# A change to a kernel

A Trainium2 kernel in raw Bass. Each change is traced through the code before it is run; then its result is given, and at the end why.

## The inputs

From the reference program:

~~~python
kernel_name = 'mk_adj_preln_d2_adj_r2_5b7474'
_drawn_inputs = setup_inputs
def setup_inputs(seed: int=0):
    np.random.seed(seed)
    _w = jnp.asarray
    def _rec_inputs():
        import jax
        import jax.numpy as jnp
        _gk = jax.random.key(seed)
        x = -0.000929 + 1 * jax.random.normal(jax.random.fold_in(_gk, 1), (4096, 128), jnp.float32)
        _w = (1.0 + jnp.arange(4096, dtype=jnp.float32)) ** (-0.5)
        _w = _w / _w.mean()
        _pij = jnp.clip(0.000976562 * _w[:, None] * _w[None, :], 0.0, 1.0)
        _a = jax.random.uniform(jax.random.fold_in(_gk, 2), (4096, 4096)) < _pij
        adj = _a.astype(jnp.int32)
        return (x, adj)
    x, adj = _rec_inputs()
    def _L0_gnn_setup():
        import jax, jax.numpy as jnp
        import numpy as np
        NEG_INF = -9000000000000000.0
        ALPHA = 0.2
        key = jax.random.key(seed)
        k1, k2, k3, k4 = jax.random.split(key, 4)
        N, F_IN, H, D = (4096, 128, 4, 32)
        h = jax.random.normal(k1, (N, F_IN), dtype=jnp.float32)
        adj = jax.random.randint(k2, (N, N), 0, 2, dtype=jnp.int32)
        W = jax.random.normal(k3, (F_IN, H * D), dtype=jnp.float32) * (1.0 / np.sqrt(F_IN))
        a = jax.random.normal(k4, (1, H, 2 * D), dtype=jnp.float32)
        return {'h': h, 'adj': adj, 'W': W, 'a': a}
    _L0_gnn_all = _L0_gnn_setup()
    _L0_gnn_in = {k: v for k, v in _L0_gnn_all.items() if k in ('W', 'a')}
    del _L0_gnn_all
    def _L1_gnn_setup():
        import jax, jax.numpy as jnp
        import numpy as np
        from jax import lax
        N = 4096
        D = 128
        CHUNK = 128
        key = jax.random.key(seed)
        k1, k2 = jax.random.split(key)
        x = jax.random.normal(k1, (N, D), dtype=jnp.float32)
        adj = jax.random.randint(k2, (N, N), 0, 2, dtype=jnp.int32)
        return {'x': x, 'adj': adj}
    _L1_gnn_all = _L1_gnn_setup()
    _L1_gnn_in = {k: v for k, v in _L1_gnn_all.items() if k in ()}
    del _L1_gnn_all
    return {'x': x, 'adj': adj, 'L0_gnn_W': _L0_gnn_in['W'], 'L0_gnn_a': _L0_gnn_in['a']}
def setup_inputs(seed=0):
    import zlib
    import numpy as np
    out = dict(_drawn_inputs(seed))
    spreads = {}
    factors = {}
    for name, (base, spread) in spreads.items():
        noise = np.random.default_rng([zlib.crc32(name.encode()), seed]).standard_normal(out[name].shape)
        drawn = base * np.exp(spread * noise) if base else spread * noise
        out[name] = jnp.asarray(drawn.astype(out[name].dtype))
    for name, factor in factors.items():
        out[name] = (out[name] * factor).astype(out[name].dtype)
    return out
~~~

## The kernel

This version passes the check below. Parts that the changes do not touch are left out, as marked.

~~~python
import itertools
from contextlib import ExitStack
import concourse.bass as bass
from concourse import mybir
F32 = mybir.dt.float32
I32 = mybir.dt.int32
I16 = mybir.dt.int16
BF16 = mybir.dt.bfloat16
F16 = mybir.dt.float16
ALU = mybir.AluOpType
ACT = mybir.ActivationFunctionType
AX = mybir.AxisListType.X
# ... lines 13 to 17 left out
    def __init__(self, eng, sem, base=0):
        self.eng, self.sem, self.base, self.n = eng, sem, base, 0
# ... lines 20 to 23 left out
def general_path(nc, x, adj, W, a, out):
    N, D = x.shape
# ... lines 26 to 60 left out
                def sem(name):
                    return ctx.enter_context(nc.semaphore(f"{tag}_{name}"))
# ... lines 63 to 164 left out
                def sem(name):
                    return ctx.enter_context(nc.semaphore(f"g0_{name}"))
# ... lines 167 to 245 left out
                def sem(name):
                    return ctx.enter_context(nc.semaphore(f"g1_{name}"))
# ... lines 248 to 289 left out
def tile_rows(table, t0, t1):
    pieces = []
    for a, b, strided in ROW_GROUPS:
        lo, hi = max(a, t0), min(b, t1)
        if lo < hi:
            rows = table[a * P:b * P, :].rearrange("(p g) d -> p g d" if strided else "(g p) d -> p g d", p=P)
            pieces.append((slice(lo, hi), rows[:, lo - a:hi - a, :]))
# ... lines 297 to 359 left out
def edge_path(nc, x, adj, W, a, out, top, missed):
    N, D = x.shape
# ... lines 362 to 368 left out
    NV, NB, NBT = plan.n, plan.blocks, plan.nb
# ... lines 370 to 388 left out
    def edge_attention():
      with ExitStack() as ctx:
        def sbl(name, shape, dt=F32):
            return ctx.enter_context(nc.sbuf_tensor(name, shape, dt))
        def sem(name):
            return ctx.enter_context(nc.semaphore(name))
        U = max(len(b) for b in plan.batches)
        XW = max(len(b) * (plan.wide(k) + plan.third(k, H)) for k, b in enumerate(plan.batches))
        SK = max(sum(u[5] for u in b) * b[0][3] for b in plan.batches)
# ... lines 398 to 414 left out
        avg = sbl("avg", [P, P])
        maskk = sbl("maskk", [P, BITS], I32)
        qpos = sbl("qpos", [P, MAXB])
        rown = sbl("rown", [P, 1])
        X = sbl("X", [P, 2, XW])
        Xb = sbl("Xb", [P, 2, XW], BF16)
        s3 = sbl("s3", [P, 3, T, H], BF16)
        s3b = sbl("s3b", [P, U, H], BF16)
        wd = sbl("wd", [P, plan.word_room])
        wi = sbl("wi", [P, UK], I32)
        assert SIZE * P >= 2 * UK * BITS
        cand = near[:, :].bitcast(I32)[:, 0:UK * BITS]
        valid = sbl("valid", [P, 3, UK])
        mid = sbl("mid", [P, U])
        per_n = sbl("per_n", [P, U])
        part = sbl("part", [P, max(len(b) * b[0][4] for b in plan.batches)])
        place = sbl("place", [P, max(plan.size[k] * max(1, plan.steps(k)) for k in range(plan.nb))])
        slot_q = sbl("slot_q", [P, SIZE])
        eq = sbl("eq", [P, 2, SK], BF16)
        sq = sbl("sq", [P, RING, H])
        jq = sbl("jq", [P, 3, SIZE])
        e = sbl("e", [P, 24, H])
        SCANNED = max(plan.size[2:])
        HALO = 32
        LINE = P + 2 * HALO
        assert max(b[0][3] for b in plan.batches[2:]) <= HALO and SCANNED * H <= P
        ee = sbl("ee", [P, 2, SCANNED + 2, H])
        ends = sbl("ends", [P, 2, 2, SCANNED + 2, H], BF16)
        stops = sbl("stops", [SCANNED * H, 2, 2 * LINE], BF16)
        upto = sbl("upto", [SCANNED * H, LINE])
        mline = sbl("mline", [SCANNED * H, LINE])
        dq = sbl("dq", [P, RING, H])
        E2 = sbl("E2", [P, SK * H])
        em = sbl("em", [P, UK, H])
        prod = em[:, :, :].rearrange("p k h -> p (k h)")[:, 0:SK]
        wsel = sbl("wsel", [P, max(len(b) * b[0][3] for b in plan.batches if 8 * b[0][4] > b[0][3])])
        mv = sbl("mv", [P, 8, H])
        mrow = sbl("mrow", [P, U, H])
        mrem = sbl("mrem", [P, U, H])
        m3 = sbl("m3", [P, 2, U, 3, H], BF16)
        sums = sbl("sums", [P, T])
        high = sbl("high", [P, NB])
        totals = sbl("totals", [P, 4])
        none = sbl("none", [P, T])
        ag = sbl("ag", [P, 2, U, D + H])
        den = sbl("den", [P, U, H])
        hp = sbl("hp_f", [P, U, D])
        ex = sbl("ex", [P, U, D])
        dnone = sbl("dnone", [P, U, P], BF16)
        mwh = sbl("mwh", [P, D + H])
        mwh3 = sbl("mwh3", [P, 3, D + H], BF16)
        stats = sbl("stats", [P, 8, 6])
        agg = sbl("agg", [P, T, 2])
        veps = sbl("veps", [P, T])
        rstd = sbl("rstd", [P, T])
        half = sbl("half", [P, T])
        bias = sbl("bias", [P, T])
        wx = OQ[:, 12:14, :].rearrange("p a b -> p (a b)")[:, 0:WX]
        abc = OQ[:, 8:10, :].rearrange("p a b -> p (a b)")
        wa = OQ[:, 10:12, :].rearrange("p a b -> p (a b)").rearrange("p (h s d) -> p h s d", h=H, s=2)
        w_in, x_in = sem("w_in"), [sem(f"x_in{c}") for c in range(4)]
        adj_in = [sem(f"adj_in{b}") for b in range(NA)]
        packed, words_used, words_summed = sem("packed"), sem("words_used"), sem("words_summed")
        consts, pchain, chain = sem("consts"), sem("pchain"), sem("chain")
        packw_ready, wx_ready = sem("packw_ready"), sem("wx_ready")
        var0_ready, rstd0_ready, c0_ready = sem("var0_ready"), sem("rstd0_ready"), sem("c0_ready")
        tr0_done, hT_ready, mm0_done, whx_ready = sem("tr0_done"), sem("hT_ready"), sem("mm0_done"), sem("whx_ready")
        wh_stored, ident_ready, summed, c0_pool = sem("wh_stored"), sem("ident_ready"), sem("summed"), sem("c0_pool")
        mean_done, mean_ready, s_copied = sem("mean_done"), sem("mean_ready"), sem("s_copied")
        mean_split = sem("mean_split")
        x_ready, off_done, r_ready, xb_ready = sem("x_ready"), sem("off_done"), sem("r_ready"), sem("xb_ready")
        mid_ready, near_ready = sem("mid_ready"), sem("near_ready")
        none_ready, dnone_ready = sem("none_ready"), sem("dnone_ready")
        sel_read, sel_done, oqt_done, oq_ready, idx_ready = sem("sel_read"), sem("sel_done"), sem("oqt_done"), sem("oq_ready"), sem("idx_ready")
        gathered = [sem(f"gathered{b}") for b in range(2)]
        e2_ready, rowe_done, max_ready, mback_done = sem("e2_ready"), sem("rowe_done"), sem("max_ready"), sem("mback_done")
        lr_ready, lines_done, ends_ready, mline_ready, mline_done = (sem("lr_ready"), sem("lines_done"), sem("ends_ready"),
                                                                     sem("mline_ready"), sem("mline_done"))
        d_ready, p_ready, g_ready, agg_done = sem("d_ready"), sem("p_ready"), sem("g_ready"), sem("agg_done")
        ag_ready = sem("ag_ready")
        keep_ready, keep_turned, keep_copied, keep_stored, flags_in = (sem("keep_ready"), sem("keep_turned"), sem("keep_copied"),
                                                                       sem("keep_stored"), sem("flags_in"))
        hp_ready, ex_ready, var1_ready, rstd1_ready = sem("hp_ready"), sem("ex_ready"), sem("var1_ready"), sem("rstd1_ready")
        h1_ready, h1_stored = sem("h1_ready"), sem("h1_stored")
        above_mean, last_h1_ready = sem("above_mean"), sem("last_h1_ready")
        block = ctx.enter_context(nc.Block("edges0"))
        oq_n = [0]
        for k in range(NBT):
            oq_n.append(oq_n[-1] + -(-plan.size[k] // 8) + (k >= 2))
        gat_need, tot = [], [0, 0]
        for k in range(NBT):
            tot[k % 2] += 16 * plan.size[k]
            gat_need.append(tot[k % 2])
        NWH = sum(len(tile_rows(wh_table, t, t + 4)) for t in range(0, T, 4))
        POINTS = 4
        FLAGS = [(0, plan.block0[NBT - 2]), (plan.block0[NBT - 2], NB)]
        POOL_LN = T // 8 - 1
        NCONST = 1 + BITS + 8 + 1
        TAKE = [1, 4, 4, 3, 3, 4, 4, 4]
        TAKE += [T - 1 - sum(TAKE)]
        def taken(k, j):
            if k < 0:
                return plan.last[0] + 1
            part = (TAKE[k] * (j + 1) // POINTS if k else TAKE[0] if j >= 0 else 0) if k < len(TAKE) else 0
            tiles = sum(TAKE[:k]) + part
            return plan.last[min(tiles, T - 1)] + 1
        def words_done(k, j):
# ... lines 522 to 532 stand in the diff
        @block.sync
        def _(sp):
            sp.dma_start(wx[:, 0:D], W).then_inc(w_in, 16)
            sp.dma_start(abc[:, :], a.rearrange("o h k -> o (h k)").broadcast_to([P, 2 * D])).then_inc(w_in, 16)
            def load_adj(m):
                if m >= NA:
                    sp.wait_ge(packed, (m - NA) // 2 + 1)
                t, c = m // 2, (m % 2) * (N // 2)
                (_, rows), = tile_rows(adj, t, t + 1)
                sp.dma_start(adjt[:, m % NA, :], rows[:, 0, c:c + N // 2]).then_inc(adj_in[m % NA], 16)
            for c in range(4):
                for ts, rows in tile_rows(x, c * T // 4, (c + 1) * T // 4):
                    sp.dma_start(xs[:, ts, :], rows).then_inc(x_in[c], 16)
                if c in (1, 2):
                    load_adj(c - 1)
            for m in range(2, 2 * T):
                load_adj(m)
            sp.wait_ge(packed, T)
            line = keep_table.rearrange("(o n) e -> o (n e)", o=1)
            loads = 0
            for f, (lo, hi) in enumerate(FLAGS):
                sp.wait_ge(keep_copied, f + 1)
                sp.dma_start(keep_table[lo:hi, :], keepT[0:hi - lo, f, :]).then_inc(keep_stored, 16)
                sp.wait_ge(keep_stored, 16 * (f + 1))
                for c in range(lo, hi, 30):
                    d = min(c + 30, hi)
                    sp.dma_start(flags[:, c * P:d * P], line[:, c * P:d * P].broadcast_to([P, (d - c) * P])).then_inc(flags_in, 16)
                    loads += 1
            sp.wait_ge(flags_in, 16 * loads)
        @block.gpsimd
        def _(pool):
            ch = Chain(pool, pchain)
            ch.step(nc.gpsimd.memset(ident[:, :], 0.0))
            nc.gpsimd.affine_select(out=ident[:, :], in_=ident[:, :], compare_op=ALU.not_equal, fill=1.0,
                                    base=0, pattern=[[-1, P]], channel_multiplier=1).then_inc(ident_ready, 1)
            nc.gpsimd.memset(half[:, :], -0.5).then_inc(consts, 1)
            for k in range(BITS):
                nc.gpsimd.memset(maskk[:, k:k + 1], (1 << (9 + k)) + C - 1).then_inc(consts, 1)
            ch.step(nc.gpsimd.iota(cnum[:, :], pattern=[[1, C]], base=0, channel_multiplier=0,
                                   allow_small_or_imprecise_dtypes=True))
            nc.gpsimd.tensor_scalar(cnum[:, :], cnum[:, :], 2.0 ** -12, None, ALU.mult).then_inc(consts, 1)
            nc.gpsimd.memset(ones_b[:, :], 2.0 ** -13).then_inc(consts, 1)
            nc.gpsimd.iota(qpos[:, :], pattern=[[P, MAXB]], base=0, channel_multiplier=1,
                           allow_small_or_imprecise_dtypes=True).then_inc(consts, 1)
            nc.gpsimd.iota(iota[:, :], pattern=[[1, P]], base=1, channel_multiplier=0,
                           allow_small_or_imprecise_dtypes=True).then_inc(consts, 1)
            nc.gpsimd.iota(iota2[:, :], pattern=[[2, MAXB * P]], base=1, channel_multiplier=0,
                           allow_small_or_imprecise_dtypes=True).then_inc(consts, 1)
            nc.gpsimd.iota(slots[:, :], pattern=[[1, 32]], base=0, channel_multiplier=0,
                           allow_small_or_imprecise_dtypes=True).then_inc(consts, 1)
            nc.gpsimd.iota(rown[:, :], pattern=[[0, 1]], base=1, channel_multiplier=1,
                           allow_small_or_imprecise_dtypes=True).then_inc(consts, 1)
            nc.gpsimd.memset(avg[:, :], 1.0 / N).then_inc(consts, 1)
            ch.step(nc.gpsimd.memset(tri[:, :], 1.0))
            ch.step(nc.gpsimd.affine_select(out=tri[:, :], in_=tri[:, :], compare_op=ALU.is_ge, fill=0.0,
                                            base=0, pattern=[[1, P]], channel_multiplier=-1))
            nc.gpsimd.affine_select(out=tri[:, :], in_=tri[:, :], compare_op=ALU.not_equal, fill=0.5,
                                    base=0, pattern=[[1, P]], channel_multiplier=-1).then_inc(consts, 1)
            pool.wait_ge(consts, NCONST)
            for c in range(4):
                g = slice(c * T // 4, (c + 1) * T // 4)
                pool.wait_ge(var0_ready, c + 1)
                for t in range(c * T // 4, c * T // 4 + POOL_LN):
                    last = nc.gpsimd.tensor_scalar(hn[:, t, :], xs[:, t, :], agg[:, t, 0:1], 0.0, ALU.subtract, ALU.max)
                last.then_inc(c0_pool, 1)
                nc.gpsimd.tensor_tensor(rstd[:, g], veps[:, g], half[:, g], ALU.pow).then_inc(rstd0_ready, 1)
            for g in range(1, T // 4):
                pool.wait_ge(whx_ready, 4 * g + 4)
                nc.gpsimd.tensor_tensor(whsum, whx[:, 0:4, 0:D] if g == 1 else whsum, whx[:, 4 * g:4 * g + 4, 0:D], ALU.add
                                        ).then_inc(summed, 1)
                pool.wait_ge(summed, g)
            pool.wait_ge(wh_stored, 16 * NWH)
            for k in range(NBT + 3):
                for j in (1, 2) if k == 5 else (k - 3,) if k > 5 else ():
                    tl = plan.tiles(j)
                    pool.wait_ge(var1_ready, 2 * j)
                    g = slice(tl[0], tl[-1] + 1)
                    ch.step(nc.gpsimd.tensor_tensor(rstd[:, g], veps[:, g], half[:, g], ALU.pow))
                    nc.gpsimd.tensor_tensor(bias[:, g], bias[:, g], rstd[:, g], ALU.mult).then_inc(rstd1_ready, 1)
                if k < NBT:
# ... lines 613 to 623 left out
                        if b == 12 and k == NBT - 1:
                            pool.wait_ge(mline_done, k - 2)
                        pool.indirect_dma_start(G[:, plan.at[k] + b, :], None, wh_table,
                                                bass.IndirectOffsetOnAxis(ap=idx[:, n:n + 1], axis=0)
                                                ).then_inc(gathered[k % 2], 16)
        @block.scalar
        def _(act):
            def sum_words(t):
                act.wait_ge(words_used, plan.last[t] + 1)
                nc.scalar.activation(ps[:, t % 2, :], ps[:, t % 2, :], ACT.Copy, accum_out=sums[:, t:t + 1]).then_inc(words_summed, 1)
            def wh_out(g):
                act.wait_ge(mm0_done, g + 1)
                if g % 2 == 0:
                    act.wait_ge(rstd0_ready, g // 2 + 1)
                for k in range(4):
                    t = 4 * g + k
                    w = ps[:, 2 + 2 * (g % 2) + k // 2, (k % 2) * WX:(k % 2 + 1) * WX]
                    nc.scalar.activation(whx[:, t, :], w, ACT.Copy, scale=rstd[:, t:t + 1]).then_inc(whx_ready, 1)
            def store_wh(g):
                act.wait_ge(whx_ready, 4 * g + 4)
                for ts, rows in tile_rows(wh_table, 4 * g, 4 * g + 4):
                    act.dma_start(rows, whx[:, ts, :]).then_inc(wh_stored, 16)
            for g in range(T // 4 + 1):
                if g < T // 4:
                    act.wait_ge(tr0_done, g + 1)
                    if g >= 2:
                        act.wait_ge(mm0_done, g - 1)
                    nc.scalar.copy(hTb[:, 4 * (g % 2):4 * (g % 2) + 4, :], ps[:, 6 + g % 2, :].rearrange("p (k q) -> p k q", k=4)
                                   ).then_inc(hT_ready, 1)
                if g >= 1:
                    wh_out(g - 1)
                if g >= 2:
                    store_wh(g - 2)
            store_wh(T // 4 - 1)
            summed_to = -1
            def sum_words_to(last):
                nonlocal summed_to
                while summed_to < min(last, T - 1):
                    summed_to += 1
                    sum_words(summed_to)
            def diagonals(k):
                tl = plan.tiles(k)
                if tl:
                    act.wait_ge(none_ready, k)
                    if k > 2:
                        act.wait_ge(agg_done, tl[0])
                for j, t in enumerate(tl, k == 2):
                    nc.scalar.activation(dnone[:, j, :], identb[:, :], ACT.Copy, scale=none[:, t:t + 1]).then_inc(dnone_ready, 1)
            def distances(k):
                for u in range(len(plan.batches[k])):
                    at, B = plan.off[k][u] * P, plan.batches[k][u][5]
                    act.wait_ge(mid_ready, k + 1)
                    if k:
                        act.wait_ge(r_ready, plan.unit0[k])
                    nc.scalar.activation(near[:, at:at + B * P], iota2[:, 0:B * P], ACT.Abs, bias=mid[:, u:u + 1],
                                         scale=per_n[:, u:u + 1]).then_inc(near_ready, 1)
            def one_hots(k):
                for j in range(0, plan.size[k], 8):
                    nb = min(8, plan.size[k] - j)
                    act.wait_ge(oqt_done, oq_n[k] + j // 8 + 1)
                    if k == 0 and j == 0:
                        act.wait_ge(s_copied, 1)
                    nc.scalar.copy(OQ[:, plan.at[k] + j:plan.at[k] + j + nb, :],
                                   ps[:, 5 - 2 * ((oq_n[k] + j // 8) % 2), :].bitcast(BF16)[:, 0:nb * P].rearrange("p (b q) -> p b q", q=P)
                                   ).then_inc(oq_ready, 1)
            def stops_out(k):
                if k >= 2:
                    n, R = oq_n[k + 1] - 1, plan.size[k] * H
                    act.wait_ge(oqt_done, n + 1)
                    if k >= 4:
                        act.wait_ge(mline_ready, k - 3)
                    nc.scalar.activation(stops[0:R, k % 2, :].rearrange("p (f c) -> p f c", f=2),
                                         ps[0:R, 5 - 2 * (n % 2), :].bitcast(BF16)[:, 0:6 * P].rearrange("p (f c) -> p f c", f=2)[:, :, P - HALO:2 * P + HALO],
                                         ACT.Copy, scale=-BIG).then_inc(oq_ready, 1)
            def exponentials(k):
                for j in plan.whole(k):
                    act.wait_ge(d_ready, j + 1)
                    bl = slice(plan.at[j], plan.at[j] + plan.size[j])
                    nc.scalar.activation(G[:, bl, D:D + H], dq[:, bl, :], ACT.Exp).then_inc(p_ready, 1)
            def elus(k):
# ... lines 704 to 711 stand in the diff
                    act.wait_ge(agg_done, t + 1)
                    if k - 2 >= 1:
                        act.wait_ge(hp_ready, k - 2)
                    nc.scalar.copy(ag[:, k % 2, j, :], ps[:, 6 + t % 2, 0:D + H]).then_inc(ag_ready, 1)
            def h1_out(f):
                tl = plan.tiles(f)
                if tl:
                    act.wait_ge(rstd1_ready, f)
                    if f == NBT - 1:
# ... lines 721 to 728 stand in the diff
                                act.wait_ge(above_mean, j + 1)
                                nc.scalar.activation(rows_h[:, j, :], rows_h[:, j, :], ACT.Copy, scale=rstd[:, t:t + 1]).then_inc(last_h1_ready, 1)
                        else:
                            nc.scalar.activation(rows_h[:, j, :], xs[:, t, :], ACT.Relu, bias=bias[:, t:t + 1],
                                                 scale=rstd[:, t:t + 1]).then_inc(h1_ready, 1)
                    if f == NBT - 1:
                        act.wait_ge(last_h1_ready, len(tl))
                    else:
                        act.wait_ge(h1_ready, tl[-1] + 1)
                    (_, rows), = tile_rows(h1_table, tl[0], tl[-1] + 1)
                    act.dma_start(rows, rows_h).then_inc(h1_stored, 16)
            sum_words_to(words_done(-1, POINTS - 1))
            for k in range(NBT + 1):
                if k in (NBT - 1, NBT):
                    f = k - NBT + 1
                    act.wait_ge(keep_turned, f + 1)
                    nb = FLAGS[f][1] - FLAGS[f][0]
                    nc.scalar.copy(keepT[0:nb, f, :], ps[0:nb, 0, :].bitcast(BF16)[:, f * P:(f + 1) * P]).then_inc(keep_copied, 1)
                if k < NBT:
                    distances(k)
                if k > 4:
                    elus(k - 3)
                diagonals(k - 2)
                sum_words_to(words_done(k, 0))
                if k > 3:
                    exponentials(k - 2)
                if k < NBT:
                    one_hots(k)
                sum_words_to(words_done(k, 1))
                if k == 1:
                    act.wait_ge(wh_stored, 16 * NWH)
                    act.wait_ge(mean_done, 1)
                    nc.scalar.copy(mwh[:, 0:D], ps[:, 7, 0:D]).then_inc(mean_ready, 1)
                sum_words_to(words_done(k, 2))
                if k == 3:
                    exponentials(1)
                if k == 4:
                    sums_out(1)
                if k > 3:
                    sums_out(k - 2)
                if k < NBT:
                    stops_out(k)
                sum_words_to(words_done(k, 3))
                if k == 4:
                    elus(1)
                if k == 5:
                    h1_out(1)
                if 4 < k < NBT:
                    h1_out(k - 3)
            exponentials(NBT - 1)
            diagonals(NBT - 1)
            sums_out(NBT - 1, slice(0, 2))
            elus(NBT - 2)
            sums_out(NBT - 1, slice(2, None))
            h1_out(NBT - 3)
            elus(NBT - 1)
            h1_out(NBT - 2)
            h1_out(NBT - 1)
            act.wait_ge(h1_stored, 16 * (NBT - 1))
        @block.tensor
        def _(pe):
            def pack(t):
                if t >= 2:
                    pe.wait_ge(words_summed, t - 1)
                o = ps[:, t % 2, :]
                for k in range(BITS):
                    m = 2 * t + k // 4
                    if k % 4 == 0:
                        pe.wait_ge(adj_in[m % NA], 16 * (m // NA + 1))
                    bits = adjt[:, m % NA, (k % 4) * C:(k % 4 + 1) * C].bitcast(F16).rearrange("p (c h) -> p c h", h=2)[:, :, 0]
                    nc.tensor.matmul(o, packw[:, k, :], bits, start=(k == 0), stop=False)
                nc.tensor.matmul(o, ones_b[:, :], cnum[:, :], start=False, stop=True).then_inc(packed, 1)
            def means():
                pe.wait_ge(summed, T // 4 - 1)
                for k in range(4):
                    last = nc.tensor.matmul(ps[:, 7, 0:D], avg[:, :], whsum[:, k, :], start=(k == 0), stop=(k == 3))
                last.then_inc(mean_done, 1)
            pe.wait_ge(ident_ready, 1)
            pe.wait_ge(wx_ready, 2)
            for g in range(T // 4 + 1):
                if g < T // 4:
                    if g % 2 == 0:
                        pe.wait_ge(c0_ready, g // 2 + 1)
                        pe.wait_ge(c0_pool, g // 2 + 1)
                    if g >= 2:
                        pe.wait_ge(hT_ready, g - 1)
                    for k in range(4):
                        last = nc.tensor.transpose(ps[:, 6 + g % 2, k * P:(k + 1) * P], hn[:, 4 * g + k, :], ident[:, :])
                    last.then_inc(tr0_done, 1)
                if g >= 1:
                    m = g - 1
                    pe.wait_ge(hT_ready, m + 1)
                    if m >= 2:
                        pe.wait_ge(whx_ready, 4 * (m - 1))
                    for k in range(4):
                        last = nc.tensor.matmul(ps[:, 2 + 2 * (m % 2) + k // 2, (k % 2) * WX:(k % 2 + 1) * WX],
                                                hTb[:, 4 * (m % 2) + k, :], wx[:, :], start=True, stop=True)
                    last.then_inc(mm0_done, 1)
                if g == 2:
                    pe.wait_ge(consts, NCONST)
                    pe.wait_ge(packw_ready, BITS + 1)
                    pack(0)
            pe.wait_ge(hT_ready, T // 4)
            pe.wait_ge(whx_ready, T)
            packs = 0
            def pack_to(last):
                nonlocal packs
                while packs < last:
                    packs += 1
                    pack(packs)
            def offsets(k):
                nu, K = len(plan.batches[k]), plan.batches[k][0][3]
                pe.wait_ge(x_ready, k + 1)
                if k:
                    pe.wait_ge(sel_read, k)
                Xk = X[:, k % 2, 0:nu * plan.wide(k)].rearrange("p (u w) -> p u w", u=nu)
                nc.tensor.matmul(ps[:, 2, 512 - nu:512], tri[:, :], Xk[:, :, K + 1], start=True, stop=True).then_inc(off_done, 1)
            def max_back(k):
                if 2 <= k < NBT:
                    R = plan.size[k] * H
                    pe.wait_ge(mline_ready, k - 1)
                    nc.tensor.transpose(ps[:, 4, 3 * P:3 * P + R], mline[0:R, HALO:HALO + P], ident[0:R, 0:R]).then_inc(mline_done, 1)
                elif plan.whole(k):
                    pe.wait_ge(max_ready, k)
                    nblk = 0
                    for j in plan.whole(k):
                        for u, unit in enumerate(plan.batches[j]):
                            for b in range(unit[5]):
                                last = nc.tensor.matmul(ps[:, 4, nblk * 12:nblk * 12 + 12], Rm[:, plan.at[j] + plan.off[j][u] + b, :],
                                                        m3[:, (k + 1) % 2, u if k > 1 else 0, :, :].rearrange("p a h -> p (a h)"),
                                                        start=True, stop=True)
                                nblk += 1
                    last.then_inc(mback_done, 1)
            def select(k):
                W_, two = plan.wide(k), plan.third(k, H)
                WT = W_ + two
                pe.wait_ge(xb_ready, k + 1)
                for u, unit in enumerate(plan.batches[k]):
                    pe.wait_ge(r_ready, plan.unit0[k] + u + 1)
                    for b in range(unit[5]):
                        o = plan.off[k][u] + b
                        if two:
# ... lines 871 to 908 left out
            def scores_by_row(j):
# ... lines 910 to 914 left out
                for u, unit in enumerate(plan.batches[j]):
                    for b in range(unit[5]):
                        o = plan.off[j][u] + b
                        last = nc.tensor.matmul(ps[:, 4, u * Kj * H:(u + 1) * Kj * H], OQ[:, plan.at[j] + o, :],
                                                E2[:, o * Kj * H:(o + 1) * Kj * H], start=(b == 0), stop=(b == unit[5] - 1))
# ... lines 920 to 981 left out
        def _(dve):
# ... lines 983 to 1201 left out
            def scores(k):
# ... lines 1203 to 1214 left out
                V.tensor_tensor(E2[:, 0:S * K * H].rearrange("p (b k h) -> p b k h", b=S, k=K), eqk, ek, ALU.mult
# ... lines 1216 to 1322 left out
            def split_scores():
                dve.wait_ge(whx_ready, T)
                s_all = whx[:, :, D + H:D + 2 * H]
                E3 = E2[:, 0:T * H].rearrange("p (t h) -> p t h", h=H)
# ... lines 1327 to 1381 left out
            last_h1 = E2[:, 0:len(tl) * D].rearrange("p (t d) -> p t d", d=D)
# ... lines 1383 to 1401 left out
    def edge_max():
      with ExitStack() as ctx:
        def sbl(name, shape, dt=F32):
            return ctx.enter_context(nc.sbuf_tensor(name, shape, dt))
        def sem(name):
            return ctx.enter_context(nc.semaphore(name))
# ... lines 1408 to 1535 left out
        def _(sp):
            for t in range(T):
# ... lines 1538 to 1540 left out
                (_, rows), = tile_rows(out, t, t + 1)
                sp.dma_start(rows[:, 0, :], rows_out[:, t, :]).then_inc(stored, 16)
# ... lines 1543 to 1573 left out
~~~

## The check

Each version is built for the chip and then run in the instruction-level simulator with its race detector on. The run must end, and the outputs must be finite and agree with the reference within bounds. A version can fail by a data race, a semaphore race, a deadlock, NaN or inf, wrong values, a read of memory that it has not written, or a refusal by the build. The simulator fills memory that was never written with NaN and refuses most reads of bytes that still belong to an earlier tile.

## Change 1, to the kernel above

~~~diff
--- before.py
+++ after.py
@@ -522,11 +522,7 @@
             return max([t for t in range(T) if plan.last[t] < taken(k, j)], default=-1)
         def ex_of(k):
             n = len(plan.tiles(k))
-            if k == 1:
-                return ex[:, U - n:U, :]
-            if k == NBT - 2:
-                return E2[:, U * D:(U + n) * D].rearrange("p (t d) -> p t d", d=D)
-            return ex[:, 0:n, :]
+            return E2[:, U * D:(U + n) * D].rearrange("p (t d) -> p t d", d=D) if k % 2 else ex[:, 0:n, :]
         def words_free(k, j):
             return min(words_done(k, j) + 2, T - 1)
         assert all(taken(k, POINTS - 1) >= plan.unit0[k + 1] + len(plan.batches[k + 1]) for k in range(NBT - 1))
@@ -704,8 +700,8 @@
                 tl = plan.tiles(k)
                 if tl:
                     act.wait_ge(hp_ready, k)
-                    if 2 < k != NBT - 2:
-                        act.wait_ge(h1_stored, 16 * min(k - 1, NBT - 3))
+                    if k > 2:
+                        act.wait_ge(h1_stored, 16 * (k - 2))
                     nc.scalar.activation(ex_of(k), hp[:, 0:len(tl), :], ACT.Exp).then_inc(ex_ready, 1)
             def sums_out(k, part=slice(None)):
                 for j, t in list(enumerate(plan.tiles(k)))[part]:
@@ -721,8 +717,6 @@
                         rows_h = E2[:, 0:len(tl) * D].rearrange("p (t d) -> p t d", d=D)
                     else:
                         rows_h = ex_of(f)
-                        if f >= 2:
-                            act.wait_ge(h1_stored, 16 * (f - 1))
                     for j, t in enumerate(tl):
                         if f == NBT - 1:
                             if j < len(tl) // 2:
~~~

### Trace

1. Hunks in order.
 - Hunk 1 (`ex_of`): odd k now uses `E2[:, U*D:(U+n)*D]` and even k uses `ex[:, 0:n, :]`. Before, k = 1 used the tail of `ex`, NBT-2 used E2, and the rest used `ex[:, 0:n, :]`.
 - Hunk 2 (`elus`): the wait before the Exp write becomes `16 * (k - 2)` for every k > 2. Before, it was `16 * min(k - 1, NBT - 3)`, skipped at NBT-2.
 - Hunk 3 (`h1_out`): `if f >= 2: act.wait_ge(h1_stored, 16 * (f - 1))` is removed. Semaphore `h1_stored` and the SBUF regions `ex` and `E2` are involved.

2. Is the E2 slice in bounds and legal? The old NBT-2 case already sliced from U*D, but n may now be larger for other k. E2 is `[P, SK * H]` and SK's value is not printed, so the exact width cannot be formed. The operand stays fp32 SBUF written by ScalarE, which is legal. No growth in allocation occurs.

3. Does E2 at U*D collide with its older use? `scores` writes `E2[:, 0:S*K*H]`, and `scores_by_row` reads it on TensorE. `max_back` takes the mline path for 2 <= k < NBT and the `max_ready` path otherwise, which suggests that row scores serve only batches 0 and 1. `elus(1)` waits `hp_ready` 1, far behind those batches' scores. The branches around the E2 write in `scores` are left out, so whether it runs for k >= 2 stays open. No finding rests on it.

4. Does the last tile group collide? `h1_out(NBT-1)` uses `E2[:, 0:len(tl)*D]`, which ends at or before U*D if len(tl) <= U. The odd-k slice starts at U*D. These are disjoint.

5. Program order of the ACT queue, from the main loop. At k = 4: `elus(1)`. At k = 5: `elus(2)`, then `h1_out(1)` and `h1_out(2)`. At k = 6: `elus(3)`, then `h1_out(3)`. At k = 7: `elus(4)`, then `h1_out(4)`. After the loop: `elus(NBT-2)`, `h1_out(NBT-3)`, `elus(NBT-1)`, `h1_out(NBT-2)`, `h1_out(NBT-1)`.

6. Can a wait starve? `elus(3)` needs 16, and store 1 was issued at k = 5. `elus(NBT-2)` needs 16*(NBT-4), issued in loop trip NBT-1. `elus(NBT-1)` needs 16*(NBT-3), issued just before it. Every needed store is already issued, so there is no deadlock.

7. Is each wait exact? Stores 1 and 2 both do `act.dma_start(rows, rows_h).then_inc(h1_stored, 16)`. Between them, `h1_out(2)` waits `rstd1_ready` 2 and `h1_ready`; neither concerns store 1. The removed line would have waited `h1_stored` 16 there. So both stores can be in flight when `elus(3)` executes `wait_ge(h1_stored, 16)`. The Trainium skill's DMA page states that a DMA's increment is up to 16 separate +1 writes by engines that finish independently. It warns that with two DMAs in flight on one semaphore, a wait can pass before the earlier has landed because the later one fills the count. Ten increments from store 1 and six from store 2 meet the 16.

8. Does the shared ACT queue order them? The same page says completion is not FIFO per issuing engine, so no. What follows: `elus(3)` writes `ex_of(3)` = E2 from U*D, the very bytes that store 1 (`ex_of(1)`) may still be reading.

9. Middle trip: at `elus(4)` the wait is 32, with store 1 not surely complete and stores 2 and 3 issued; again the increments mix. End: `elus(NBT-1)` waits 16*(NBT-3) with store NBT-3 the latest issued. That is the total of all stores issued then, so this one is exact. The final `act.wait_ge(h1_stored, 16 * (NBT - 1))` is also a full total.

10. Was the earlier form free of this? `h1_out(f)` waited 16*(f-1) before issuing for 2 <= f < NBT-1, so only one store was outstanding at each intermediate wait. The last store could join NBT-2's, but only the full-total wait follows. The removed line is what kept the count unambiguous.

11. Weighing: the wait in `elus(3)` can be met by increments of two unordered DMAs, and this holds by structure. The data overlap on E2 is a consequence of it. The scores/E2 overlap is only an unproven possibility. The forecast is a semaphore race on `h1_stored`.

Verdict before the run: it fails with a semaphore race (chance of passing: 10 in 100).

### Result

The version failed with a semaphore race.

~~~text
SemaphoreRace: Activation (I-1042) waits for semaphore $173 h1_stored >= 16, which can be met by Activation (I-1017) (incremented it to 16) and also by Activation (I-1021) (incremented it to 32): on hardware the wait may pass after either.
~~~

## Trying a fix

Step 7 found this: Activation I-1042 is the wait of `elus(3)`, and I-1017 and I-1021 are likely stores 1 and 2, with nothing between them. The repair must complete store f - 1 before store f is issued; waiting at the `dma_start` leaves the work before it free.

~~~diff
--- before.py
+++ after.py
@@ -730,4 +730,6 @@
                     else:
                         act.wait_ge(h1_ready, tl[-1] + 1)
+                        if f >= 2:
+                            act.wait_ge(h1_stored, 16 * (f - 1))
                     (_, rows), = tile_rows(h1_table, tl[0], tl[-1] + 1)
                     act.dma_start(rows, rows_h).then_inc(h1_stored, 16)
~~~

Store 2 now follows the full 16 of store 1, so its increments are ordered after those that `elus(3)` counts; the same holds for 32 in `elus(4)` and later. The last store is followed only by the wait for the full total. Every awaited store is already issued, so no deadlock arises, and no space is added. The remaining risk is a left-out use of E2 that overlaps the odd groups, which the first fault may have hidden. Chance of passing: 84 in 100.

The patched version passed the check.

The run confirms that ordering the stores removes the race; the patched version was not run on a chip. The fault is cured, with more order than the buffers need: for f from 2 to `NBT - 4`, stores f - 1 and f no longer overlap, though they read different buffers. "with nothing between them" is too strong: `rstd1_ready` and `h1_ready` waits stand there. "The repair must complete store f - 1" is false: waits in `elus` for the total of the stores issued by then would also serve. No hunk was tested alone.

## Why change 1 failed

The deciding rule is the Trainium skill's DMA page: a DMA's 16 comes as separate increments from engines that finish independently, so two DMAs in flight on one semaphore can fill a count together.

Before the change two lines protected this place. The wait in `h1_out` kept the stores apart, and the old `elus(3)` waited for 32, the total of both stores. The race took the lowered wait of hunk 2 as well as the removed line.

A chip could be harmed: `elus(3)` may overwrite the E2 bytes that store 1 is still reading (not run).

The trace in hindsight. The trace's forecast was right. Steps 7 and 8 decided it and hold. The last sentence of step 10 is false: the old waits in `elus`, `16 * min(k - 1, NBT - 3)`, already asked for the total of the stores issued by then, so they were unambiguous without the removed line. Only with hunk 2's lower wait does that line become the missing guard. Step 3 rested on left-out branches around the E2 write in `scores`, and step 2 on the unprinted SK. The patched version keeps the same E2 slices and passed, which settles both doubts, that of step 3 for the simulator only.

To carry over. When a change drops a wait between DMAs that share one semaphore, or lowers the count of a wait on it, check every later partial-count wait for whether a newer DMA's increments could already be filling it. Keep the DMAs ordered, wait for the total issued, or give each alternating buffer its own semaphore.
